# A change to a kernel

A Trainium2 kernel in raw Bass. Each change is traced through the code before it is run; then its result is given, and at the end why.

## The inputs

From the reference program:

~~~python
kernel_name = 'mk_flamingo_gated_d2_seqx_r2_8e8914'
~~~

The reference program's inputs, by name, type and shape:

~~~text
x: float32 [2, 2048, 512]
ctx_1024: float32 [2, 154, 512]
mask_Bx1xSxS2_ik1: int32 [2, 1, 2048, 154]
g_xattn: float32 [2]
g_ffn: float32 [2]
L0_xattn_wq: float32 [512, 512]
L0_xattn_wk: float32 [512, 512]
L0_xattn_wv: float32 [512, 512]
L0_xattn_wo: float32 [512, 512]
L0_xattn_bq: float32 [512]
L0_xattn_bk: float32 [512]
L0_xattn_bv: float32 [512]
L0_xattn_bo: float32 [512]
L0_ffn_gate_w: float32 [512, 64]
L0_ffn_shared_gate_w: float32 [512, 1]
L0_ffn_shared_gate_up_w: float32 [512, 2048]
L0_ffn_shared_down_w: float32 [1024, 512]
L0_ffn_expert_gate_up_w: float32 [64, 512, 512]
L0_ffn_expert_down_w: float32 [64, 256, 512]
L1_xattn_wq: float32 [512, 512]
L1_xattn_wk: float32 [512, 512]
L1_xattn_wv: float32 [512, 512]
L1_ffn_W_Q: float32 [512, 512]
L1_ffn_W_K: float32 [512, 512]
L1_ffn_W_O: float32 [512, 512]
L1_ffn_W_inv: float32 [512, 512]
L1_ffn_V_fwd: float32 [8, 512, 64]
L1_ffn_W_fwd: float32 [8, 512, 64]
L1_ffn_U_fwd: float32 [8, 512, 64]
L1_ffn_b_fwd: float32 [8, 512]
L1_ffn_V_inv: float32 [8, 512, 64]
L1_ffn_W_inv_exp: float32 [8, 512, 64]
L1_ffn_U_inv: float32 [8, 512, 64]
L1_ffn_b_inv: float32 [8, 512]
L1_ffn_router_w1: float32 [512, 512]
L1_ffn_router_b1: float32 [512]
L1_ffn_router_w2: float32 [8, 512]
L1_ffn_router_b2: float32 [8]
L1_ffn_alpha_bi: float32 []
L1_ffn_expert_bias: float32 [8]
~~~

## The kernel

This version passes the check below. Parts that the changes do not touch are left out, as marked.

~~~python
from contextlib import ExitStack
import concourse.bass as bass
from concourse import mybir
F32, F16, BF16 = mybir.dt.float32, mybir.dt.float16, mybir.dt.bfloat16
U32 = mybir.dt.uint32
ALU, ACT = mybir.AluOpType, mybir.ActivationFunctionType
AX = mybir.AxisListType
P = 128
D = 512
KT = D // P
BATCH, SEQ, CTX = 2, 2048, 154
T = BATCH * SEQ
BLK = 512
TPB = BLK // P
NBB = SEQ // BLK
HEADS, HD = 16, 32
HH = HEADS // 2
REM = CTX - P
HG = P // HD
E, TOPK, CAP = 64, 8, 256
SLOTS = E * CAP
EI = 256
IS = 1024
FB = IS // P
RH, KE, RR = 512, 8, 64
KR = KE * RR
WS = 256.0
EPS = 1e-5
BIG = 65536.0
EPL = 16
class Engine:
    def __init__(self, eng, sem):
        self.eng, self.sem, self.n = eng, sem, 0
    def mark(self, ins):
        ins.then_inc(self.sem, 1)
        self.n += 1
        return (self.sem, self.n)
    def need(self, *tokens):
        for sem, value in tokens:
            self.eng.wait_ge(sem, value)
class Port:
    def __init__(self, sem):
        self.sem, self.n = sem, 0
    def mark(self, ins):
        ins.then_inc(self.sem, 16)
        self.n += 16
        return (self.sem, self.n)
class SoftPort:
    def __init__(self, sem, per_turn):
        self.sem, self.per_turn, self.n, self.base = sem, per_turn, 0, 0
    def turn(self, g):
        self.base = g * self.per_turn
    def mark(self, ins):
        ins.then_inc(self.sem, 16)
        self.n += 16
        return (self.sem, self.base + self.n)
class Ring:
    def __init__(self, bufs):
        self.bufs = bufs
        self.reset()
    def reset(self):
        self.free, self.was, self.at = [()] * len(self.bufs), [()] * len(self.bufs), 0
    def take(self):
        i = self.at % len(self.bufs)
        self.at += 1
        free = self.free[i]
        assert free is not None, "taken before its last user gave it back"
        self.was[i], self.free[i] = free, None
        return self.bufs[i], i, free
    def give(self, i, *tokens):
        self.free[i] = tokens
class Core:
    def __init__(self, nc, ctx):
        self.nc, self.ctx = nc, ctx
        self.sems, self.ports, self.soft = [], [], []
        self.engines = []
        for name, engine in (("tensor", nc.tensor), ("scalar", nc.scalar), ("vector", nc.vector),
                             ("gpsimd", nc.gpsimd), ("sync", nc.sync)):
            sem = ctx.enter_context(nc.semaphore(f"s_{name}"))
            self.engines.append(Engine(engine, sem))
            self.sems.append(sem)
        self.pe, self.act, self.vec, self.pool, self.sp = self.engines
        self.idle = ctx.enter_context(nc.sbuf_tensor("idle", [P, 2], F32))
        nc.gpsimd.memset(self.idle[:, :], 0.0)
    def port(self, name):
        sem = self.ctx.enter_context(self.nc.semaphore(name))
        self.sems.append(sem)
        self.ports.append(Port(sem))
        return self.ports[-1]
    def soft_port(self, name, per_turn):
        self.soft.append(SoftPort(self.ctx.enter_context(self.nc.semaphore(name)), per_turn))
        return self.soft[-1]
    def meet(self):
        for p in self.ports:
            if p.n:
                self.sp.need((p.sem, p.n))
        for p in self.soft:
            if p.n:
                assert p.n == p.per_turn
                self.pool.need((p.sem, p.base + p.n))
        if any(p.n for p in self.soft):
            self.nc.gpsimd.tensor_tensor(self.idle[:, 0:1], self.idle[:, 1:2], self.idle[:, 1:2], ALU.add)
        self.nc.all_engine_barrier()
        for sem in self.sems:
            self.nc.sync.sem_clear(sem)
        self.nc.all_engine_barrier()
        for e in self.engines:
            e.n = 0
        for p in self.ports + self.soft:
            p.n = 0
def split3(c, out, lhs, rhs, ks, start=True, stop=True):
    n = len(ks)
    for i, k in enumerate(ks):
        for j, (a, b) in enumerate(((0, 0), (0, 1), (1, 0))):
            mm = c.nc.tensor.matmul(out, lhs(a, k), rhs(b, k), start=start and i == 0 and j == 0,
                                    stop=stop and i == n - 1 and j == 2)
    return mm
def load_split(c, stage, port, dst, src, after=(), dst_free=()):
    c.sp.need(*after)
    got = port.mark(c.nc.sync.dma_start(stage, src))
    c.act.need(got, *dst_free)
    hi = c.act.mark(c.nc.scalar.activation(dst(0), stage, ACT.Copy, scale=WS))
    c.vec.need(hi, got)
    return (c.vec.mark(c.nc.vector.scalar_tensor_tensor(dst(1), stage, WS, dst(0), ALU.mult, ALU.subtract)),)
class NormBuffers:
    def __init__(self, c, ctx, tag, banks, turned=2, nx=3):
        nc = c.nc
        sb = lambda n, s, d: ctx.enter_context(nc.sbuf_tensor(f"{tag}_{n}", s, d))
# ... lines 129 to 138 left out
    def reset(self):
        for r in (self.x, self.z, self.zs, self.zT):
            r.reset()
def load_tokens(c, nb, src, row):
    x, i, free = nb.x.take()
    c.sp.need(*free)
    got = nb.px[i].mark(c.nc.sync.dma_start(
        x[:, :, :], src[bass.ds(row, BLK), :].rearrange("(t p) d -> p t d", p=P)))
    return x, i, got
def statistics(c, K, nb, w):
    nc, x = c.nc, w["x"]
    c.vec.need(w["got"])
    for t in range(TPB):
        tok = c.vec.mark(nc.vector.bn_stats(nb.stats[:, t, :], x[:, t, :]))
    c.vec.need(tok)
    for t in range(TPB):
        tok = c.vec.mark(nc.vector.bn_aggr(nb.mv[:, t, :], nb.stats[:, t, :]))
    c.act.need(tok)
    sd = c.act.mark(nc.scalar.activation(nb.sd[:, :], nb.mv[:, :, 1], ACT.Sqrt, bias=K.eps[:, 0:1]))
    c.vec.need(sd)
    w["rstd"] = c.vec.mark(nc.vector.reciprocal(nb.rstd[:, :], nb.sd[:, :]))
def high_half(c, nb, w, t):
    nc = c.nc
    z, i, free = nb.z.take()
    c.vec.need(w["rstd"], *free)
    w["x_done"] = c.vec.mark(nc.vector.tensor_scalar(z[:, :], w["x"][:, t, :], nb.mv[:, t, 0:1],
                                                     nb.rstd[:, t:t + 1], ALU.subtract, ALU.mult))
    zs, j, free = nb.zs.take()
    c.act.need(w["x_done"], *free)
    w["high", t] = (z, i, zs, j, c.act.mark(nc.scalar.copy(zs[:, 0, :], z[:, :])))
def low_half(c, nb, w, t, low):
    z, i, zs, j, hi = w["high", t]
    low.need(hi)
    lo = low.mark(low.eng.tensor_tensor(zs[:, 1, :], z[:, :], zs[:, 0, :], ALU.subtract))
    nb.z.give(i, lo)
    w["zs", t] = (zs, j, lo)
def halves(c, nb, w, t, low):
    high_half(c, nb, w, t)
    low_half(c, nb, w, t, low)
# ... lines 178 to 183 left out
    bank, bi, free = nb.banks.take()
# ... lines 185 to 197 left out
def place(h):
    return (h % HG) * (HH // HG) + h // HG
class Consts:
    pass
def constants(c, ctx, I):
    nc, K = c.nc, Consts()
    sb = lambda n, s, d: ctx.enter_context(nc.sbuf_tensor(n, s, d))
    K.id32, K.id16, K.eps = sb("id32", [P, P], F32), sb("id16", [P, P], F16), sb("eps", [P, 1], F32)
    K.gates, K.tg, K.tgw = sb("gates", [P, 4], F32), sb("tg", [P, 4], F32), sb("tgw", [P, 4], F32)
    pg = c.port("gates_in")
    tok = c.pool.mark(nc.gpsimd.memset(K.id32[:, :], 0.0))
    c.pool.need(tok)
    tok = c.pool.mark(nc.gpsimd.affine_select(out=K.id32[:, :], in_=K.id32[:, :], compare_op=ALU.not_equal,
                                              fill=1.0, base=0, pattern=[[-1, P]], channel_multiplier=1))
    c.vec.need(tok)
    c.vec.mark(nc.vector.tensor_copy(K.id16[:, :], K.id32[:, :]))
    c.vec.mark(nc.vector.memset(K.eps[:, :], EPS))
    for i, g in enumerate((I["g_xattn"], I["g_ffn"])):
        got = pg.mark(nc.sync.dma_start(K.gates[:, 2 * i:2 * i + 2],
                                        g.rearrange("(a n) -> a n", a=1).broadcast_to([P, 2])))
        c.sp.need(got)
    c.act.need(got)
    tok = c.act.mark(nc.scalar.activation(K.tg[:, :], K.gates[:, :], ACT.Tanh))
    c.vec.need(tok)
# ... lines 222 to 224 left out
def attention(c, K, I, layer, src, dst, R=None, oute=None):
    nc = c.nc
    L0 = layer == 0
    with ExitStack() as ctx:
        sb = lambda n, s, d: ctx.enter_context(nc.sbuf_tensor(f"at{layer}_{n}", s, d))
        port = lambda n: c.port(f"at{layer}_{n}")
        gen = Ring([ctx.enter_context(nc.psum_tensor(f"at{layer}_g{i}", [P, 512], F32)) for i in range(2)])
        trp = Ring([ctx.enter_context(nc.psum_tensor(f"at{layer}_t{i}", [P, 512], F32)) for i in range(2)])
        S = ctx.enter_context(nc.psum_tensor(f"at{layer}_S", [P, HH, 256], F32))
# ... lines 234 to 237 left out
        V = sb("V", [P, HEADS, P], F32)
        VR = sb("VR", [P, KT, P], F32)
        qT = Ring([sb(f"qT{i}", [P, KT, BLK], F32) for i in range(2)])
        s = Ring([sb(f"s{i}", [P, HH, CTX], F32) for i in range(3 if L0 else 2)])
        prob = Ring([sb(f"p{i}", [P, HH * (P + HD)], F32) for i in range(2)])
        pT = Ring([sb(f"pT{i}", [P, HH + 2, BLK], F32) for i in range(2)])
# ... lines 244 to 250 left out
        pv.mark(nc.sync.dma_start(wv[:, :, :], wv_d))
        if L0:
            wo = sb("wo", [P, 2, KT, D], F16)
            oT = Ring([sb(f"oT{i}", [P, 2, KT, BLK], F16) for i in range(1)])
# ... lines 255 to 262 left out
            with nc.allow_non_contiguous_dma(reason="biases by head dim, once"):
                for dstb, n in ((bq, "bq"), (bk, "bk")):
                    got = pb.mark(nc.sync.dma_start(dstb[:, :], I[f"L0_xattn_{n}"].rearrange("(k p) -> p k", p=P)))
            for dstb, n in ((bv, "bv"), (bo, "bo")):
                got = pb.mark(nc.sync.dma_start(dstb[:, :], I[f"L0_xattn_{n}"].rearrange("(a n) -> a n", a=1)
                                                .broadcast_to([P, D])))
            c.vec.need(got)
            c.vec.mark(nc.vector.tensor_scalar(bqs[:, :], bq[:, :], HD ** -0.5, None, ALU.mult))
            c.vec.mark(nc.vector.tensor_scalar(tbo[:, :], bo[:, :], K.tg[:, 0:1], None, ALU.mult))
        else:
            oF = Ring([sb(f"oF{i}", [P, KT, BLK], F32) for i in range(1)])
        turned_ctx = sb("ctx", [P, KT, CTX + P], F32) if L0 else oF.bufs[0]
        kctx, rctx = turned_ctx[:, :, 0:CTX], turned_ctx[:, :, CTX:CTX + P]
        c.vec.mark(nc.vector.memset(V[:, :, :], 0.0))
        c.vec.mark(nc.vector.memset(VR[:, :, :], 0.0))
        for b in prob.bufs:
            c.pool.mark(nc.gpsimd.memset(b[:, :], 0.0))
        if not L0:
            rb = ReturnBuffers(c, ctx)
        c.meet()
        with nc.Fori(0, BATCH) as g:
            for r in (gen, trp, qT, s, prob, pT, mx, sm, rs, *((oT, lim) if L0 else (oF,))):
                r.reset()
            nrm.reset()
            if not L0:
                rb.turn(g)
            gotc = pc.mark(nc.sync.dma_start(kctx[:, :, :], I["ctxT"][bass.ds(g, 1), :, :]
                                             .rearrange("a (k p) n -> p (a k) n", p=P)))
            gotr = pr.mark(nc.sync.dma_start(rctx[:, :, :], I["ctxR"][bass.ds(g, 1), :, :]
                                             .rearrange("a (k p) n -> p (a k) n", p=P)))
            blocks = {}
            def load(b):
                row = g * SEQ + b * BLK
                x, xi, got = load_tokens(c, nrm, src, row)
                w = blocks[b] = dict(x=x, xi=xi, got=got, row=row, tile=g * (SEQ // P) + b * TPB)
                if L0:
                    c.sp.need(*mask_free[0])
                    w["mask"] = pm.mark(nc.sync.dma_start(limi[0][:, :, :], I["mask"][bass.ds(row, BLK), :]
                                                          .rearrange("(t p) n -> p t n", p=P)))
            mask_free = [()]
            def limits(b):
                l, li, free = lim.take()
                c.vec.need(blocks[b]["mask"], *free)
                a = c.vec.mark(nc.vector.tensor_scalar(l[:, :, :], limi[0][:, :, :], 0.0, None, ALU.not_equal))
                mask_free[0] = (a,)
                c.vec.need(a)
                a = c.vec.mark(nc.vector.tensor_scalar(l[:, :, :], l[:, :, :], 1e30, -1e30, ALU.mult, ALU.add))
                c.vec.need(a)
                a = c.vec.mark(nc.vector.tensor_scalar(l[:, :, :], l[:, :, :], 100.0, None, ALU.add))
                blocks[b]["m"] = (l, li, a)
            def gather_returns_begin(b):
                begin_returns(c, R, rb, blocks[b])
            def gather_returns(b, t):
                gather_tile(c, rb, oute, blocks[b], t)
            def add_returns(b, t):
                add_tile(c, rb, blocks[b], t)
            def stats(b):
                statistics(c, K, nrm, blocks[b])
            def prepare_low(b, t):
                low_half(c, nrm, blocks[b], t, c.vec)
            def turn_z(b, t):
                turn_tile(c, K, nrm, blocks[b], t)
            def prepare(b, t):
                w = blocks[b]
                high_half(c, nrm, w, t)
                w["x_ready"] = w["x_done"]
                if L0:
                    c.pool.need(w["x_done"])
                    w["x_ready"] = c.pool.mark(nc.gpsimd.tensor_tensor(w["x"][:, t, :], w["x"][:, t, :],
                                                                       tbo[:, :], ALU.add))
            def project(b, m):
                w = blocks[b]
                if m == 0:
                    w["q"], w["qi"], free = qT.take()
                    c.act.need(*free)
                    c.pe.need(*w["turned"])
                bank, bi, free = gen.take()
                c.pe.need(*free)
                mm = split3(c, bank[:, :], lambda h, k: wq[:, h, k, m * P:(m + 1) * P],
                            lambda h, k: w["zT"][:, h, k, :], range(KT))
                tok = c.pe.mark(mm)
                c.act.need(tok)
                sc = HD ** -0.5 / WS
                if L0:
                    out = c.act.mark(nc.scalar.activation(w["q"][:, m, :], bank[:, :], ACT.Identity,
                                                          bias=bqs[:, m:m + 1], scale=sc))
                else:
                    out = c.act.mark(nc.scalar.activation(w["q"][:, m, :], bank[:, :], ACT.Copy, scale=sc))
                gen.give(bi, out)
                w["q_ready", m] = out
                if m == KT - 1:
                    nrm.zT.give(w["zi"], tok)
            score_free = [()]
            def scores(b, u, t):
                w = blocks[b]
                c.pe.need(w["q_ready", 2 * u + 1], *score_free[0])
                for h in range(HH):
                    o, m = HD * (h % HG), 2 * u + h // HG
                    mm = nc.tensor.matmul(S[:, place(h), 0:CTX], w["q"][o:o + HD, m, t * P:(t + 1) * P],
                                          KTn[o:o + HD, m, :], start=True, stop=True)
                tok = c.pe.mark(mm)
                if (u, t) == (1, TPB - 1):
                    qT.give(w["qi"], tok)
                sb_, si, free = s.take()
                (c.vec if L0 else c.act).need(*free)
                mxb, mi, free = mx.take()
                c.vec.need(*free)
# ... lines 370 to 373 left out
                c.vec.need(tok)
                if L0:
                    l, li, lt = w["m"]
                    c.vec.need(lt)
# ... lines 378 to 390 left out
            def exponentials(v):
                c.act.need(v["neg"])
                for h in range(HH):
                    v["ex"] = c.act.mark(nc.scalar.activation(
                        v["s"][:, h, :], v["s"][:, h, :] if L0 else S[:, h, 0:CTX], ACT.Exp,
                        bias=v["mx"][:, h:h + 1], accum_out=v["sm"][:, h:h + 1]))
                mx.give(v["mi"], v["ex"])
                if not L0:
                    score_free[0] = (v["ex"],)
            def probabilities(v):
                sb_, smb, rsb = v["s"], v["sm"], v["rs"]
                pb_, v["pi"], free = prob.take()
                c.pool.need(*free)
                v["p"] = pb_
                c.vec.need(v["ex"])
                r = c.vec.mark(nc.vector.reciprocal(rsb[:, :], smb[:, :]))
                sm.give(v["smi"], r)
                c.pool.need(r, v["ex"])
                main = pb_[:, 0:HH * P].rearrange("p (h n) -> p h n", h=HH)
                rem = pb_[:, HH * P:].rearrange("p (j r n) -> p r j n", r=HG, n=HD)
                srem = sb_[:, :, P:CTX].rearrange("p (r j) n -> p r j n", r=HG)
                rrem = rsb[:, :].rearrange("p (r j) -> p r j", r=HG)[:, :, :, None]
                nc.gpsimd.tensor_tensor(main, sb_[:, :, 0:P], rsb[:, :, None].broadcast_to([P, HH, P]), ALU.mult)
                tok = c.pool.mark(nc.gpsimd.tensor_tensor(rem[:, :, :, 0:REM], srem,
                                                          rrem.broadcast_to([P, HG, HH // HG, REM]), ALU.mult))
                s.give(v["si"], tok)
                rs.give(v["ri"], tok)
                v["p_ready"] = tok
            def turn(v):
                if v["t"] == 0:
                    blocks[v["b"]]["pT", v["u"]] = (*pT.take(), [])
                c.pe.need(v["p_ready"])
                turn_keys(v, 0, c.act)
                turn_keys(v, 4, c.act)
            def turn_rest(v):
                tok = turn_keys(v, HH, c.vec)
                prob.give(v["pi"], tok)
            def turn_keys(v, j0, e):
# ... lines 429 to 442 left out
                return tok
            def values(b, u, gi):
                w = blocks[b]
                ptb, pti, _, ready = w["pT", u]
                c.pe.need(v_ready[0], *ready)
                if (u, gi) == (0, 0):
                    w["o"], w["oi"], free = (oT if L0 else oF).take()
                    c.act.need(*free)
                    c.vec.need(*(oT if L0 else oF).was[w["oi"]])
                    w["o_ready"] = []
                grp = 2 * u + gi
                bank, bi, free = gen.take()
                c.pe.need(*free)
                for j in range(HG):
                    nc.tensor.matmul(bank[:, :], V[:, grp * HG + j, :],
                                     ptb[:, place(gi * HG + j), :],
                                     start=(j == 0), stop=False)
                tok = c.pe.mark(nc.tensor.matmul(bank[:, :], VR[:, grp, :], ptb[:, HH + gi, :],
                                                 start=False, stop=True))
                c.act.need(tok)
                if L0:
                    hi = c.act.mark(nc.scalar.copy(w["o"][:, 0, grp, :], bank[:, :]))
                    c.vec.need(hi)
                    out = c.vec.mark(nc.vector.tensor_tensor(w["o"][:, 1, grp, :], bank[:, :],
                                                             w["o"][:, 0, grp, :], ALU.subtract))
                else:
                    out = c.act.mark(nc.scalar.copy(w["o"][:, grp, :], bank[:, :]))
                gen.give(bi, out)
                w["o_ready"].append(out)
                if gi == 1:
                    pT.give(pti, tok)
            def finish(b, tiles):
# ... lines 475 to 477 left out
                for t in tiles:
                    bank, bi, free = gen.take()
                    c.pe.need(*free)
                    if L0:
                        mm = split3(c, bank[:, :], lambda h, k: w["o"][:, h, k, t * P:(t + 1) * P],
                                    lambda h, k: wo[:, h, k, :], range(KT))
# ... lines 484 to 489 left out
                    out = c.vec.mark(nc.vector.scalar_tensor_tensor(
                        x[:, t, :], bank[:, :], K.tgw[:, 0:1] if L0 else K.tg[:, 1:2], x[:, t, :],
                        ALU.mult, ALU.add))
                    gen.give(bi, out)
                if TPB - 1 not in tiles:
                    return
                (oT if L0 else oF).give(w["oi"], tok)
                c.sp.need(out)
                st = pst[xi].mark(nc.sync.dma_start(
# ... lines 499 to 503 left out
            for m in range(KT):
# ... lines 505 to 510 left out
                c.vec.need(tok)
                if L0:
                    out = c.vec.mark(nc.vector.tensor_scalar(KTn[:, m, :], bank[:, 0:CTX], bk[:, m:m + 1],
                                                             None, ALU.add))
                else:
                    out = c.vec.mark(nc.vector.tensor_copy(KTn[:, m, :], bank[:, 0:CTX]))
                gen.give(bi, out)
            c.pe.need(out)
            def value_rows(rem):
                bank, bi, free = gen.take()
                c.pe.need(*free)
                for k in range(KT):
                    mm = nc.tensor.matmul(bank[:, :], rctx[:, k, :] if rem else kctx[:, k, 0:P], wv[:, k, :],
                                          start=(k == 0), stop=(k == KT - 1))
                tok = c.pe.mark(mm)
                c.vec.need(tok)
                for h in range(HG):
                    rows = slice(HD * h, HD * h + HD) if rem else slice(0, P)
                    o = (VR[rows, :, HD * h:HD * h + HD] if rem else
                         V[:, :, :].rearrange("p (g h) n -> p g h n", h=HG)[:, :, h, HD * h:HD * h + HD])
                    i_ = bank[:, :].rearrange("p (g h n) -> p g h n", g=KT, h=HG)[rows, :, h, :]
                    if L0:
                        b_ = bv[:, :].rearrange("p (g h n) -> p g h n", g=KT, h=HG)[rows, :, h, :]
                        out = c.vec.mark(nc.vector.tensor_tensor(o, i_, b_, ALU.add))
                    else:
                        out = c.vec.mark(nc.vector.tensor_copy(o, i_))
                gen.give(bi, out)
                v_ready[0] = out
            v_ready = [()]
            UPB = 2 * TPB
            lag = 1 if L0 else 0
            order = {prepare_low: 0, turn_z: 2, prepare: 3}
            units = [(b, u, t) for b in range(NBB) for u in range(2) for t in range(TPB)]
            steps = len(units) + 9
            tasks = {n: [] for n in range(-1, steps)}
            def plan(n, f, *args):
                tasks[max(n, -1)].append((f, args))
            plan(1, value_rows, 0)
            plan(2, value_rows, 1)
            for b in range(NBB):
                n = b * UPB
                if b:
                    plan(n - 13, load, b)
                if L0:
                    plan(n - 7, limits, b)
                else:
                    plan(n - 13, gather_returns_begin, b)
                    for t in range(TPB):
                        plan(n + (-13, -12, -10, -9)[t], gather_returns, b, t)
                        plan(n + (-11, -10, -9, -8)[t], add_returns, b, t)
                ready = n - (7 if L0 else 4)
                plan(ready - 4, stats, b)
                for t in range(0, TPB, 2):
                    for at, f in ((-3, prepare), (-2, prepare_low), (-2, turn_z)):
                        for t_ in (t, t + 1):
                            plan(ready + at + t // 2, f, b, t_)
                for m in range(KT):
                    plan(n + ((-7, -7, -6, -6) if L0 else (-4, -2, 0, 2))[m], project, b, m)
                for u in range(2):
                    for gi in range(2):
                        plan(n + TPB * (u + 1) + 2 + lag + gi * (1 if L0 else 2), values, b, u, gi)
                for t in range(TPB):
                    plan(n + UPB + (5 + t // 2 if L0 else 5), finish, b, [t])
            for f, args in tasks[-1]:
                f(*args)
            v = {}
            for n in range(steps):
                if n - lag - 1 in v:
                    probabilities(v[n - lag - 1])
                if n < len(units):
                    v[n] = scores(*units[n])
                if n - lag - 2 in v:
                    turn(v[n - lag - 2])
                if n - lag in v:
                    exponentials(v[n - lag])
                for f, args in sorted(tasks[n], key=lambda job: order.get(job[0], 1)):
                    f(*args)
                if n - lag - 2 in v:
                    turn_rest(v[n - lag - 2])
            c.meet()
class Routing:
    def __init__(self, nc, ctx):
        sb = lambda n, s, d: ctx.enter_context(nc.sbuf_tensor(n, s, d))
        self.slots = sb("slots", [P, T // P, TOPK], U32)
        self.weights = sb("weights", [P, T // P, TOPK], F32)
def shared_and_route(c, K, I, R, src, dst, zrows, ids):
    nc = c.nc
    with ExitStack() as ctx:
        sb = lambda n, s, d: ctx.enter_context(nc.sbuf_tensor(f"sh_{n}", s, d))
        port = lambda n: c.port(f"sh_{n}")
        ps = lambda n, s: ctx.enter_context(nc.psum_tensor(f"sh_{n}", s, F32))
        gen = Ring([ps(f"g{i}", [P, 512]) for i in range(3)])
        gu = Ring([ps(f"gu{i}", [P, 2, 512]) for i in range(2)])
        LG = ps("LG", [P, TPB, E + 1])
        nrm = NormBuffers(c, ctx, "sh", gen)
        wgu, wdn = sb("wgu", [P, 2, KT, 2 * IS], F16), sb("wdn", [P, 2, FB, D], F16)
        wgt = sb("wgt", [P, 2, KT, E + 1], F16)
        actT = sb("actT", [P, 2, FB, BLK], F16)
        act32 = Ring([sb(f"a{i}", [P, BLK], F32) for i in range(2)])
        silu = Ring([sb(f"si{i}", [P, BLK], F32) for i in range(2)])
        stage = nrm.x.bufs
        pst, pz, psc = [port(f"st{i}") for i in range(3)], port("z"), [c.soft_port(f"sh_sc{i}", 16 * TPB * TOPK * NBB // 2) for i in range(2)]
        pzs = [port(f"zs{i}") for i in range(2)]
        tri, ones = sb("tri", [P, P], BF16), sb("ones", [P, P], BF16)
# ... lines 615 to 620 left out
        M = sb("M", [P, TPB, E], BF16)
        top, idx, idxf = sb("top", [P, TPB, TOPK], F32), sb("idx", [P, TPB, TOPK], U32), sb("idxf", [P, TPB, TOPK], F32)
        mx, sm, rs = sb("mx", [P, TPB], F32), sb("sm", [P, TPB], F32), sb("rs", [P, TPB], F32)
        w8, slot, far = sb("w8", [P, TPB, TOPK], F32), sb("slot", [P, TPB, E], F32), sb("far", [P, TPB, E], F32)
        eq, slotk = sb("eq", [P, TPB, TOPK, E], F32), sb("slotk", [P, TPB, TOPK], F32)
        kept = sb("kept", [P, TPB, TOPK], F32)
        slotu = Ring([sb(f"su{i}", [P, TPB, TOPK], U32) for i in range(2)])
        sg = sb("sg", [P, TPB], F32)
        wgu_d = I["L0_ffn_shared_gate_up_w"].rearrange("(k p) n -> p k n", p=P)
# ... lines 630 to 634 left out
        used = [()] * len(stage)
        for n, (src_, piece) in enumerate(pieces):
            i = n % len(stage)
            used[i] = load_split(c, stage[i][:, :, 0:src_.shape[-1]], pst[i], piece, src_, after=used[i])
        a = c.pool.mark(nc.gpsimd.memset(one32[:, :], 1.0))
        c.pool.need(a)
        a = c.pool.mark(nc.gpsimd.affine_select(out=one32[:, :], in_=one32[:, :], compare_op=ALU.is_gt, fill=0.0,
                                                base=0, pattern=[[1, P]], channel_multiplier=-1))
        b = c.pool.mark(nc.gpsimd.iota(iexpi[:, :], pattern=[[CAP, E]], base=0, channel_multiplier=0))
        b = c.pool.mark(nc.gpsimd.iota(toki[:, :], pattern=[[P, TPB]], base=0, channel_multiplier=1))
        c.vec.need(a, b)
        c.vec.mark(nc.vector.tensor_copy(tri[:, :], one32[:, :]))
# ... lines 647 to 655 left out
        with nc.Fori(0, BATCH) as g:
# ... lines 657 to 662 left out
            def load(b):
                row = g * SEQ + b * BLK
                x, xi, got = load_tokens(c, nrm, src, row)
                blocks[b] = dict(x=x, xi=xi, got=got, row=row)
            def keep_rows(b, t):
                w = blocks[b]
                halves(c, nrm, w, t, c.vec)
                zs, j, lo = w["zs", t]
                c.sp.need(lo)
                w["stored", t] = pzs[j].mark(nc.sync.dma_start(
                    zrows[bass.ds(w["row"] + t * P, P), :], zs[:, :, :].rearrange("p h d -> p (h d)")))
            def turn_rows(b, t):
                turn_tile(c, K, nrm, blocks[b], t, stored=(blocks[b]["stored", t],))
            def logits(b):
                w = blocks[b]
                c.pe.need(*w["turned"], *held["LG"])
                for t in range(TPB):
                    mm = split3(c, LG[:, t, :], lambda h, k: w["zT"][:, h, k, t * P:(t + 1) * P],
                                lambda h, k: wgt[:, h, k, :], range(KT))
                w["logits"] = c.pe.mark(mm)
            def choose(b):
# ... lines 684 to 707 left out
                c.vec.need(a, e2)
                c.vec.mark(v.tensor_tensor(w8[:, :, :], top[:, :, :], rs[:, :, None].broadcast_to([P, TPB, TOPK]),
                                           ALU.mult))
                a = c.vec.mark(v.tensor_scalar(sg[:, :], sg[:, :], 1.0, None, ALU.add))
# ... lines 712 to 715 left out
            def positions(b):
# ... lines 717 to 739 left out
                held["pos"] = (d,)
                shape = [P, TPB, TOPK, E]
                a = c.vec.mark(v.tensor_tensor(eq[:, :, :, :], iexp[:, None, None, :].broadcast_to(shape),
                                               idxf[:, :, :, None].broadcast_to(shape), ALU.is_equal))
# ... lines 744 to 753 left out
                tl = bass.ds(g * (SEQ // P) + b * TPB, TPB)
                c.vec.mark(v.tensor_copy(R.slots[:, tl, :], slotk[:, :, :]))
                c.vec.mark(v.tensor_copy(tk[:, :], tokf[:, :]))
                a = c.vec.mark(v.tensor_copy(su[:, :, :], slotk[:, :, :]))
# ... lines 758 to 760 left out
                c.vec.need(k)
                k = c.vec.mark(v.tensor_tensor(R.weights[:, tl, :], w8[:, :, :], kept[:, :, :], ALU.mult))
                held["route"] = (k, tok)
                c.pool.need(a)
                for t in range(TPB):
                    for j in range(TOPK):
                        s_ = psc[si].mark(nc.gpsimd.indirect_dma_start(
                            ids, bass.IndirectOffsetOnAxis(su[:, t, j:j + 1], 0), tk[:, t:t + 1], None,
                            bounds_check=SLOTS - 1, oob_is_err=False))
# ... lines 770 to 796 left out
            def low(b):
                a_, ai, hi, f = blocks[b]["a"]
                c.vec.need(hi)
                lo = c.vec.mark(nc.vector.tensor_tensor(actT[:, 1, f, :], a_[:, :], actT[:, 0, f, :], ALU.subtract))
                act32.give(ai, lo)
                blocks[b]["lo"] = lo
# ... lines 803 to 827 left out
            choose(0)
            for b in range(NBB):
                nxt = b + 1 < NBB
                if nxt:
                    load(b + 1)
# ... lines 833 to 850 left out
def experts(c, K, I, zrows, ids, oute):
    nc = c.nc
    with ExitStack() as ctx:
        sb = lambda n, s, d: ctx.enter_context(nc.sbuf_tensor(f"ex_{n}", s, d))
        port = lambda n: c.port(f"ex_{n}")
        ps = lambda n, s: ctx.enter_context(nc.psum_tensor(f"ex_{n}", s, F32))
        NS = CAP // P
        EK = EI // P
        tr = Ring([ps(f"t{i}", [P, 512]) for i in range(2)])
        gu = Ring([ps(f"gu{i}", [P, 2, 512]) for i in range(2)])
        ob = Ring([ps(f"o{i}", [P, 512]) for i in range(2)])
        rows, idxu = sb("rows", [P, P], F32), sb("idxu", [P, E * NS], U32)
        cols = sb("cols", [P, EPL * NS], U32)
        st1 = Ring([sb(f"w1_{i}", [P, KT, 2 * EI], F32) for i in range(3)])
# ... lines 865 to 872 left out
        p1, p2 = [port(f"w1{i}") for i in range(3)], [port(f"w2{i}") for i in range(3)]
        px, po, pi = [c.soft_port(f"ex_x{i}", 16 * EPL * NS // 4) for i in range(4)], [port(f"o{i}") for i in range(2)], port("ids")
        got = pi.mark(nc.sync.dma_start(rows[:, :], ids.rearrange("(r n) a -> r (n a)", r=P)))
        c.pe.need(got)
        bank, _, free = tr.take()
        c.pe.need(*free)
        tok = c.pe.mark(nc.tensor.transpose(bank[:, 0:P], rows[:, :], K.id32[:, :]))
        c.vec.need(tok)
        c.vec.mark(nc.vector.tensor_copy(idxu[:, :], bank[:, 0:P]))
        c.meet()
        with nc.Fori(0, E // EPL) as g:
# ... lines 884 to 889 left out
            def fetch(e):
# ... lines 891 to 902 left out
                for s in range(NS):
                    x, xi, free = xg.take()
                    c.pool.need(*free)
                    c.pool.need(ci)
                    n = e * NS + s
                    gx = px[xi].mark(nc.gpsimd.indirect_dma_start(
                        x[:, :, :, :].rearrange("p h k n -> p (h k n)"), None, zrows,
                        bass.IndirectOffsetOnAxis(cols[:, n:n + 1], 0)))
# ... lines 911 to 931 left out
            def turn_rows(e):
                q = ex[e]
                xt, q["xti"], xT_free = xT.take()
                q["xT"], q["xTr"] = xt, []
                for s, (x, xi, gx) in enumerate(q["x"]):
                    bank, bi, free = tr.take()
                    c.pe.need(gx, *free)
# ... lines 939 to 950 left out
            def up(e):
                q = ex[e]
                bank, bi, free = gu.take()
                c.pe.need(*q["xTr"], *q["w1r"], *free)
                for f in range(2 * EK):
                    mm = split3(c, bank[:, f // EK, (f % EK) * CAP:(f % EK + 1) * CAP],
                                lambda h, k: q["w1"][:, h, k, f * P:(f + 1) * P],
                                lambda h, k: q["xT"][:, h, k, :], range(KT))
                q["up"] = tok = c.pe.mark(mm)
                w1.give(q["j1"], tok)
                xT.give(q["xti"], tok)
                q["bank"], q["bi"] = bank, bi
            def activate(e):
# ... lines 964 to 966 left out
                G, U = (q["bank"][:, j, :].rearrange("p (k n) -> p k n", k=EK) for j in range(2))
# ... lines 968 to 982 left out
            def down(e):
                q = ex[e]
                c.pe.need(q["aTr"], q["w2r"])
                o, oi, free = o32.take()
                c.act.need(*free)
                for s in range(NS):
                    bank, bi, free = ob.take()
                    c.pe.need(*free)
                    mm = split3(c, bank[:, :], lambda h, k: q["aT"][:, h, k, s * P:(s + 1) * P],
                                lambda h, k: q["w2"][:, h, k, :], range(EK))
                    tok = c.pe.mark(mm)
                    c.act.need(tok)
                    out = c.act.mark(nc.scalar.activation(o[:, s, :], bank[:, :], ACT.Copy, scale=1.0 / WS))
                    ob.give(bi, out)
                w2.give(q["j2"], tok)
                aT.give(q["ati"], tok)
                c.sp.need(out)
                st = po[oi].mark(nc.sync.dma_start(
                    oute[bass.ds((g * EPL + e) * CAP, CAP), :].rearrange("(s p) d -> p s d", p=P), o[:, :, :]))
                o32.give(oi, st)
            fetch(0)
            fetch(1)
            split_weights(0)
            turn_rows(0)
            fetch(2)
            up(0)
            split_weights(1)
            turn_rows(1)
            activate(0)
            for e in range(EPL):
                if e + 1 < EPL:
                    up(e + 1)
                if e + 3 < EPL:
                    fetch(e + 3)
                if e + 2 < EPL:
                    split_weights(e + 2)
                    turn_rows(e + 2)
                if e + 1 < EPL:
                    activate(e + 1)
                down(e)
            c.meet()
class ReturnBuffers:
    def __init__(self, c, ctx):
        nc = c.nc
        sb = lambda n, s, d: ctx.enter_context(nc.sbuf_tensor(f"rt_{n}", s, d))
        self.rows = Ring([sb(f"g{i}", [P, TOPK, D], F32) for i in range(2)])
        self.slots, self.weights = sb("at", [P, TPB, TOPK], U32), sb("w", [P, TPB, TOPK], F32)
        self.ports = [c.soft_port(f"rt_p{i}", 16 * TOPK * TPB * NBB // 2) for i in range(2)]
        for b in self.rows.bufs:
            c.vec.mark(nc.vector.memset(b[:, :, :], 0.0))
    def turn(self, g):
        self.rows.reset()
        self.gathered, self.added = (), ()
        for q in self.ports:
            q.turn(g)
def begin_returns(c, R, rb, w):
    nc = c.nc
    c.vec.need(*rb.gathered, *rb.added)
    w["slots"] = c.vec.mark(nc.vector.tensor_copy(rb.slots[:, :, :], R.slots[:, bass.ds(w["tile"], TPB), :]))
    w["weights"] = c.vec.mark(nc.vector.tensor_copy(rb.weights[:, :, :], R.weights[:, bass.ds(w["tile"], TPB), :]))
def gather_tile(c, rb, oute, w, t):
    buf, bi, free = rb.rows.take()
    c.pool.need(w["slots"], *free)
    for k in range(TOPK):
        tok = rb.ports[bi].mark(c.nc.gpsimd.indirect_dma_start(
            buf[:, k, :], None, oute, bass.IndirectOffsetOnAxis(rb.slots[:, t, k:k + 1], 0),
            bounds_check=SLOTS - 1, oob_is_err=False))
    rb.gathered = (tok,)
    w["rows", t] = (buf, bi, tok)
def add_tile(c, rb, w, t):
    x = w["x"]
    buf, bi, tok = w["rows", t]
    c.vec.need(w["got"], w["weights"], tok)
    for k in range(TOPK):
        a = c.vec.mark(c.nc.vector.scalar_tensor_tensor(x[:, t, :], buf[:, k, :], rb.weights[:, t, k:k + 1],
                                                        x[:, t, :], ALU.mult, ALU.add))
        c.vec.need(a)
    rb.rows.give(bi, a)
    rb.added = (a,)
def fused_experts(c, K, I, src, dst):
    nc = c.nc
    PS = 1.0 / 64.0
    with ExitStack() as ctx:
        sb = lambda n, s, d: ctx.enter_context(nc.sbuf_tensor(f"fe_{n}", s, d))
        port = lambda n: c.port(f"fe_{n}")
        ps = lambda n, s: ctx.enter_context(nc.psum_tensor(f"fe_{n}", s, F32))
        gen = Ring([ps(f"g{i}", [P, 512]) for i in range(2)])
        trio = Ring([ps(f"p{i}", [P, 3, 512]) for i in range(2)])
        nrm = NormBuffers(c, ctx, "fe", gen)
        NJ = 2 * KR // P
        left, right = ([sb(f"{n}{i}", [P, 2, KT, KR], F16) for i in range(2)] for n in ("lf", "rt"))
        router = [sb(f"ro{i}", [P, 2, KT, RH], F16) for i in range(2)]
        up = sb("up", [P, 2, NJ, D], F16)
        cz = Ring([sb(f"cz{i}", [P, KT, BLK], F32) for i in range(2)])
        czs = sb("czs", [P, 2, KT, BLK], F16)
        h32 = Ring([sb(f"h{i}", [P, KT, BLK], F32) for i in range(2)])
        prodT = sb("prodT", [P, 2, NJ, BLK], F16)
        t32, p32, c32 = (Ring([sb(f"{n}{i}", [P, BLK], F32) for i in range(2)]) for n in ("t", "pp", "c"))
        r2 = sb("r2", [P, KT, KE], F32)
        b1 = sb("b1", [P, KT], F32)
        b2, b2x, alpha = sb("b2", [P, KE], F32), sb("b2x", [P, KE], F32), sb("alpha", [P, 1], F32)
        bo = sb("bo", [2 * KE, 2, D], F16)
        sel32, sel = sb("sel32", [2 * KE, NJ, P], F32), sb("sel", [2 * KE, NJ, P], F16)
        lg, ex = sb("lg", [P, TPB, 2, KE], F32), sb("exr", [P, TPB, 2, KE], F32)
        mx, sm, rs = (sb(n, [P, TPB, 2], F32) for n in ("mx", "sm", "rs"))
        wr = sb("wr", [P, TPB, 2, KE], F32)
        wT = Ring([sb(f"wT{i}", [2 * KE, 2, BLK], F16) for i in range(2)])
        ni, nf = sb("ni", [P, SEQ // P], mybir.dt.int32), sb("nf", [P, SEQ // P], F32)
        pst = [port(f"st{i}") for i in range(3)]
        psm = port("small")
        view = lambda n: I["L1_ffn_" + n].rearrange("(k p) m -> p k m", p=P)
        stages = Ring(nrm.x.bufs)
        spare = [b[:, :, :].bitcast(F16).rearrange("p k (h n) -> p h k n", h=2) for b in h32.bufs]
        wq, wk, inv, inv_q, inv_k = *nrm.zT.bufs, czs, prodT[:, :, 0:KT, :], prodT[:, :, KT:NJ, :]
        factors_ = Ring(spare)
        def fetch(name, buf, dst_free=(), width=D):
            stage, i, free = stages.take()
            used = load_split(c, stage[:, :, 0:width], nrm.px[i], lambda h: buf[:, h, :, 0:width], view(name),
                              after=free, dst_free=dst_free)
            stages.give(i, *used)
            return used
        def factor(name, width=D):
            b, i, free = factors_.take()
            return b, i, fetch(name, b, free, width)
# ... lines 1107 to 1117 left out
        def chain(lhs, lhs_in, rhs, rhs_in, out, after=()):
# ... lines 1119 to 1130 left out
            return tok, (lo,)
        into = lambda buf: lambda h, m: buf[:, h, m, :]
        chain(wq, q_in, w1, w1_in, into(router[0]))
        _, inv_q_in = chain(inv, inv_in, wq, (), into(inv_q))
        inv_read, inv_k_in = chain(inv, (), wk, k_in, into(inv_k))
        ahead = factor("V_fwd")
        tok, _ = chain(inv_q, inv_q_in, w1, (), into(router[1]))
        factors_.give(w1i, tok)
        f_, fi, f_in = ahead
        for name, lhs, lhs_in, dst_ in (("W_fwd", wq, (), left[0]), ("W_inv_exp", wk, (), right[0]),
# ... lines 1141 to 1146 left out
            f_, fi, f_in = ahead
        for i, (name, width) in enumerate((("U_inv", D), ("bT", P))):
            ahead = factor(name, width)
            tok, _ = chain(f_, f_in, wo, wo_in, lambda h, m: up[:, h, i * KT + m, :])
# ... lines 1151 to 1153 left out
        bank, bi, free = gen.take()
        c.pe.need(*bT_in, *free)
        tok = c.pe.mark(split3(c, bank[:, :], lambda h, k: bT[:, h, k, 0:P], lambda h, k: wo[:, h, k, :], range(KT)))
# ... lines 1157 to 1159 left out
        gen.give(bi, c.vec.mark(nc.vector.scalar_tensor_tensor(bo[:, 1, :], bank[0:2 * KE, :], PS / WS, bo[:, 0, :],
                                                               ALU.mult, ALU.subtract)))
        a = c.pool.mark(nc.gpsimd.memset(sel32[:, :, :], 1.0))
        c.pool.need(a)
        a = c.pool.mark(nc.gpsimd.affine_select(out=sel32[:, :, :], in_=sel32[:, :, :], compare_op=ALU.is_ge, fill=0.0,
                                                base=0, pattern=[[P, NJ], [1, P]], channel_multiplier=-RR))
        c.pool.need(a)
        a = c.pool.mark(nc.gpsimd.affine_select(out=sel32[:, :, :], in_=sel32[:, :, :], compare_op=ALU.is_ge, fill=0.0,
                                                base=RR - 1, pattern=[[-P, NJ], [-1, P]], channel_multiplier=RR))
        b_ = c.pool.mark(nc.gpsimd.iota(ni[:, :], pattern=[[P, SEQ // P]], base=1, channel_multiplier=1))
        c.vec.need(a, b_, sm_in)
        c.vec.mark(nc.vector.tensor_copy(sel[:, :, :], sel32[:, :, :]))
# ... lines 1172 to 1178 left out
        with nc.Fori(0, BATCH) as g:
# ... lines 1180 to 1183 left out
            def load(b):
                row_ = g * SEQ + b * BLK
                x, xi, got = load_tokens(c, nrm, src, row_)
                blocks[b] = dict(x=x, xi=xi, got=got, row=row_)
            def running(b):
                w = blocks[b]
# ... lines 1190 to 1202 left out
            def halve(b):
                w = blocks[b]
                c.act.need(w["scan"], *held["czs"])
                for k in range(KT):
                    hi = c.act.mark(nc.scalar.copy(czs[:, 0, k, :], w["cz"][:, k, :]))
                    c.pool.need(hi)
                    w["czs"] = c.pool.mark(nc.gpsimd.tensor_tensor(czs[:, 1, k, :], w["cz"][:, k, :],
                                                                   czs[:, 0, k, :], ALU.subtract))
                w["cz_used"] = (w["czs"],)
            def route(b):
# ... lines 1213 to 1217 left out
                for r in range(2):
# ... lines 1219 to 1229 left out
                    hidden.append((h_, hi_, a))
                for r, (h_, hi_, a) in enumerate(hidden):
                    bank, bi, free = gen.take()
                    c.pe.need(*free)
# ... lines 1234 to 1305 left out
            def weigh(b, j):
# ... lines 1307 to 1320 left out
                hi = c.act.mark(nc.scalar.copy(prodT[:, 0, j, :], p_[:, :]))
                c.pool.need(hi)
                lo = c.pool.mark(nc.gpsimd.tensor_tensor(prodT[:, 1, j, :], p_[:, :], prodT[:, 0, j, :], ALU.subtract))
                p32.give(pi, lo)
# ... lines 1325 to 1379 left out
def program(nc, I, out):
    scratch = lambda n, s, d: nc.dram_tensor(n, s, d, kind="Internal").ap()
    x1, xp, x3 = (scratch(n, (T, D), F32) for n in ("x1", "xp", "x3"))
    zrows, ids = scratch("zrows", (T, 2 * D), F16), scratch("ids", (SLOTS, 1), F32)
    oute = scratch("oute", (SLOTS, D), F32)
    with ExitStack() as ctx:
        c = Core(nc, ctx)
        K = constants(c, ctx, I)
        R = Routing(nc, ctx)
# ... lines 1389 to 1391 left out
        attention(c, K, I, 1, xp, x3, R=R, oute=oute)
# ... lines 1393 to 1420 left out
def kernel(**inputs):
    import concourse.bacc as _bacc
    from concourse.bass_utils import run_bass_kernel_spmd as _run
    nc = _bacc.Bacc("TRN2", target_bir_lowering=False, num_devices=1)
    arrays = layout(inputs)
    I = {n: nc.dram_tensor(n, v.shape, mybir.dt.from_np(v.dtype), kind="ExternalInput").ap()
         for n, v in arrays.items()}
    out = nc.dram_tensor("out", (T, D), F32, kind="ExternalOutput").ap()
    program(nc, I, out)
    r = _run(nc, [arrays], core_ids=[0])
    return r.results[0]["out"].reshape(BATCH, SEQ, D)
~~~

## The check

Each version is built for the chip and then run in the instruction-level simulator with its race detector on. The run must end, and the outputs must be finite and agree with the reference within bounds. A version can fail by a data race, a semaphore race, a deadlock, NaN or inf, wrong values, a read of memory that it has not written, or a refusal by the build. The simulator fills memory that was never written with NaN and refuses most reads of bytes that still belong to an earlier tile.

## Change 1, to the kernel above

~~~diff
--- before.py
+++ after.py
@@ -312,10 +312,10 @@
                 blocks[b]["m"] = (l, li, a)
             def gather_returns_begin(b):
                 begin_returns(c, R, rb, blocks[b])
-            def gather_returns(b, t):
-                gather_tile(c, rb, oute, blocks[b], t)
-            def add_returns(b, t):
-                add_tile(c, rb, blocks[b], t)
+            def gather_returns(b, t, ks):
+                gather_tile(c, rb, oute, blocks[b], t, ks)
+            def add_returns(b, t, ks):
+                add_tile(c, rb, blocks[b], t, ks)
             def stats(b):
                 statistics(c, K, nrm, blocks[b])
             def prepare_low(b, t):
@@ -556,16 +556,24 @@
                 else:
                     plan(n - 13, gather_returns_begin, b)
                     for t in range(TPB):
-                        plan(n + (-13, -12, -10, -9)[t], gather_returns, b, t)
-                        plan(n + (-11, -10, -9, -8)[t], add_returns, b, t)
-                ready = n - (7 if L0 else 4)
+                        if b < 2:
+                            if t < 2:
+                                plan(n - 9, gather_returns, b, t, range(TOPK))
+                            else:
+                                plan(n - 10 + t, gather_returns, b, t, range(TOPK))
+                            plan(n - 8 + t if b else -1, add_returns, b, t, range(TOPK))
+                            continue
+                        for half, ks in enumerate((range(TOPK // 2), range(TOPK // 2, TOPK))):
+                            plan(n - 13 + 2 * t + half, gather_returns, b, t, ks)
+                            plan(n - 12 + 2 * t + half, add_returns, b, t, ks)
+                ready = n - (7 if L0 else 1)
                 plan(ready - 4, stats, b)
                 for t in range(0, TPB, 2):
                     for at, f in ((-3, prepare), (-2, prepare_low), (-2, turn_z)):
                         for t_ in (t, t + 1):
                             plan(ready + at + t // 2, f, b, t_)
                 for m in range(KT):
-                    plan(n + ((-7, -7, -6, -6) if L0 else (-4, -2, 0, 2))[m], project, b, m)
+                    plan(n + ((-7, -7, -6, -6) if L0 else (-1, -1, 1, 3))[m], project, b, m)
                 for u in range(2):
                     for gi in range(2):
                         plan(n + TPB * (u + 1) + 2 + lag + gi * (1 if L0 else 2), values, b, u, gi)
@@ -1027,37 +1035,44 @@
         sb = lambda n, s, d: ctx.enter_context(nc.sbuf_tensor(f"rt_{n}", s, d))
         self.rows = Ring([sb(f"g{i}", [P, TOPK, D], F32) for i in range(2)])
         self.slots, self.weights = sb("at", [P, TPB, TOPK], U32), sb("w", [P, TPB, TOPK], F32)
-        self.ports = [c.soft_port(f"rt_p{i}", 16 * TOPK * TPB * NBB // 2) for i in range(2)]
+        self.ports = [[c.soft_port(f"rt_p{i}{h}", 16 * TOPK // 2 * TPB * NBB // 2) for h in range(2)]
+                      for i in range(2)]
         for b in self.rows.bufs:
             c.vec.mark(nc.vector.memset(b[:, :, :], 0.0))
     def turn(self, g):
         self.rows.reset()
         self.gathered, self.added = (), ()
-        for q in self.ports:
+        for q in self.ports[0] + self.ports[1]:
             q.turn(g)
 def begin_returns(c, R, rb, w):
     nc = c.nc
     c.vec.need(*rb.gathered, *rb.added)
     w["slots"] = c.vec.mark(nc.vector.tensor_copy(rb.slots[:, :, :], R.slots[:, bass.ds(w["tile"], TPB), :]))
     w["weights"] = c.vec.mark(nc.vector.tensor_copy(rb.weights[:, :, :], R.weights[:, bass.ds(w["tile"], TPB), :]))
-def gather_tile(c, rb, oute, w, t):
-    buf, bi, free = rb.rows.take()
-    c.pool.need(w["slots"], *free)
-    for k in range(TOPK):
-        tok = rb.ports[bi].mark(c.nc.gpsimd.indirect_dma_start(
+def gather_tile(c, rb, oute, w, t, ks):
+    if ks[0] == 0:
+        buf, bi, free = rb.rows.take()
+        c.pool.need(w["slots"], *free)
+        w["rows", t] = (buf, bi, {})
+    buf, bi, got = w["rows", t]
+    for k in ks:
+        half = k // (TOPK // 2)
+        got[half] = rb.ports[bi][half].mark(c.nc.gpsimd.indirect_dma_start(
             buf[:, k, :], None, oute, bass.IndirectOffsetOnAxis(rb.slots[:, t, k:k + 1], 0),
             bounds_check=SLOTS - 1, oob_is_err=False))
-    rb.gathered = (tok,)
-    w["rows", t] = (buf, bi, tok)
-def add_tile(c, rb, w, t):
+    rb.gathered = tuple(got.values())
+def add_tile(c, rb, w, t, ks):
     x = w["x"]
-    buf, bi, tok = w["rows", t]
-    c.vec.need(w["got"], w["weights"], tok)
-    for k in range(TOPK):
+    buf, bi, got = w["rows", t]
+    c.vec.need(w["got"], w["weights"])
+    for k in ks:
+        if k % (TOPK // 2) == 0:
+            c.vec.need(got[k // (TOPK // 2)])
         a = c.vec.mark(c.nc.vector.scalar_tensor_tensor(x[:, t, :], buf[:, k, :], rb.weights[:, t, k:k + 1],
                                                         x[:, t, :], ALU.mult, ALU.add))
         c.vec.need(a)
-    rb.rows.give(bi, a)
+    if ks[-1] == TOPK - 1:
+        rb.rows.give(bi, a)
     rb.added = (a,)
 def fused_experts(c, K, I, src, dst):
     nc = c.nc
~~~

### Trace

1. Diff, in order.
   - `gather_returns`/`add_returns` gain `ks`.
   - The layer-1 plan changes. Blocks 0 and 1 gather whole tiles, blocks 2 and 3 gather halves of four k. `ready` moves from n-4 to n-1, and project offsets become (-1,-1,1,3).
   - `ReturnBuffers.ports` becomes 2x2 soft ports, one per row buffer and half. `turn` walks all four.
   - `gather_tile` takes a row buffer only when `ks[0] == 0` and stores a dict of tokens. `rb.gathered` is that dict's values.
   - `add_tile` waits per half and gives the buffer only after k=7.

2. Port totals. `meet` asserts `p.n == p.per_turn`. The new constant is 16*8//2 = 64, times 4 = 256, times 4 = 1024, //2 = 512. Each port sees 8 tiles per turn (16 tiles alternating over two buffers) times 4 gathers times 16 = 512. Whole tiles of blocks 0 and 1 split as k//4, also 4 per half. The assertion holds, and base g*512 continues exactly from the previous turn's total. `turn` reaches `self.ports[0] + self.ports[1]`, all four.

3. Block 0, n=0. Everything at or below -1 lands in `tasks[-1]`, run in insertion order, unsorted. Sequence: begin(0); gather(0,0), add(0,0); gather(0,1), add(0,1); gather(0,2), add(0,2); gather(0,3), add(0,3). Takes are buffers 0,1,0,1, each given before the next take of it. Then stats (-5), prepare/low/turn for tiles 0,1 then 2,3, then project m=0 and m=1, all in -1. Projects 2 and 3 fall at steps 1 and 3. `load(0)` is not visible in the plan; its call lies in left-out lines, and the diff does not move it.

4. Block 1, n=8. load(1) and begin(1) go to -1, after all of block 0's work. gather(1,0) and gather(1,1): n-9 = -1, taking buffers 0 and 1. add(1,t) is at steps 0,1,2,3. gather(1,2) is at step 0, gather(1,3) at step 1. Is buffer 0 given before gather(1,2) takes it? Both have sort key 1 and the sort is stable. add(1,0) was inserted under t=0, before gather(1,2) under t=2, so the give comes first. At step 1, add(1,1) likewise precedes gather(1,3). No `free is not None` assertion fires.

5. Block 2, n=16. load(2) and begin(2) are at step 3, where add(1,3) also lies; add(1,3) was inserted earlier. Tile 0: gather halves at 3,4, add halves at 4,5. Tile 1: 5,6 and 6,7. Tile 2: 7,8 and 8,9. Tile 3: 9,10 and 10,11. Tile 2 takes buffer 0 at step 7 after the give at 5; tile 3 takes buffer 1 at 9 after the give at 7. Block 3, n=24: begin at 11, inserted behind block 2's last half at 11; its last half is at 19. Every add half follows the gather half it reads, so `got[k // 4]` always has its key.

6. Can `begin_returns` overwrite `rb.slots` while an indirect gather still reads them? It waits on `rb.gathered`, only the last tile's two halves. Earlier tiles of the block were each waited for on VectorE by `c.vec.need(got[...])` at k=0 and k=4, earlier in the same stream. For block 2, tokens of gather(1,3) cover both ports of buffer 1, and add(1,2) already waited for both ports of buffer 0. All slot readers have ended. `rb.weights` is read only by VectorE, and `c.vec.need(a)` follows each reader.

7. Does the second half gather miss a wait for the free buffer or slots? `c.pool.need(w["slots"], *free)` appears only with ks[0]==0. The second half is issued later on the same GpSimd stream, whose earlier waits have already passed. The buffer was freed as a whole after k=7 (`if ks[-1] == TOPK - 1`), so one wait covers all eight rows.

8. Can one DMA's increments satisfy another's wait? The Trainium skill's DMA page warns that in-flight DMAs sharing a semaphore can fill an intermediate count. Here port [0][0] after tile 0 stands at 64, and the wait is for 64, all four gathers. The next increment on that port belongs to tile 2, whose issue waits on the add token of tile 0, later than that wait. During add half 0, half 1 may be in flight, but on port [0][1] and on rows 4..7 of the buffer. Counts and bytes are disjoint.

9. Are x rows complete before statistics? Block 1: last add at 3, stats at 8-5=3. Blocks 2 and 3: last half at n-5, stats at n-5. In each case adds were inserted first, and the loop ends with `c.vec.need(a)`. Block 0 has the same sequence in -1. `bn_stats` therefore reads finished sums; add also waits on `w["got"]` before touching x.

10. Normalisation rings. Offsets are prepare n-4,n-3; low and turn n-3,n-2. At n-3 the sort runs low(0,1), turn(0,1), then prepare(2,3), the same relative pattern as before, shifted three steps. `turn_tile` is partly left out. project m=0 at n-1 follows the last turn at n-2. zT is given at n+3 by project m=3; the next block's first turn is at n+5, so even one buffer would serve. `nb.mv` is rewritten at n+3, after this block's prepares at n-3.

11. Queries. scores at step n needs `w["q_ready", 1]`, produced at n-1. For u=1 at step n+4 it needs `("q_ready", 3)`, produced in the tasks of n+3. One ScalarE count covers m=2 as well. Writes to q columns m=2,3 overlap reads of m=0,1 only, which are different bytes. qT: blocks 0 and 1 take at -1 and 7; block 0 is given by scores at step 7, and block 2 takes at 15.

12. x ring: load(b) stays at n-13 and finish at n+13, so its take/give order is untouched. gen is taken and given inside each project call, so moving those calls leaves none held. `values` at 6 still follows both `value_rows`, and the oF/ctx alias keeps its order.

13. Deadlock? Every wait names a token already returned by an earlier traced instruction, and each engine executes in trace order. The added VectorE waits on gathers point backwards too, so no cycle arises. SBUF does not grow; two semaphores are added, small against the 256 on the core, of which some are reserved.

14. Weighing. No key, ring, count or order was found broken. The riskiest new access is VectorE reading rows 0..3 of a buffer while gathers fill rows 4..7. It is closed by `c.vec.need(got[k // (TOPK // 2)])` on a separate port per half. Next is the same-step placement of the last add and stats, closed by stable insertion order. The residue is in the left-out parts of `turn_tile`, `turn_keys` and `finish`. The forecast is that the version passes.

Verdict before the run: it passes the check (chance of passing: 93 in 100).

### Result

The version passed the check.

## Why change 1 passed

A near version failed with a semaphore race:

~~~text
SemaphoreRace: DVE (I-10660) waits for semaphore $159 rt_p0 >= 576, which can be met by Pool (I-10591) (incremented it to 528), Pool (I-10594) (incremented it to 544), Pool (I-10597) (incremented it to 560), Pool (I-10600) (incremented it to 576) and also by Pool (I-10670) (incremented it to 592), Pool (I-10673) (incremented it to 608), Pool (I-10676) (incremented it to 624), Pool (I-10679) (incremented it to 640): on hardware the wait may pass after either.
~~~

From that version to this one:

~~~diff
--- before.py
+++ after.py
@@ -1036,5 +1036,6 @@
         self.rows = Ring([sb(f"g{i}", [P, TOPK, D], F32) for i in range(2)])
         self.slots, self.weights = sb("at", [P, TPB, TOPK], U32), sb("w", [P, TPB, TOPK], F32)
-        self.ports = [c.soft_port(f"rt_p{i}", 16 * TOPK * TPB * NBB // 2) for i in range(2)]
+        self.ports = [[c.soft_port(f"rt_p{i}{h}", 16 * TOPK // 2 * TPB * NBB // 2) for h in range(2)]
+                      for i in range(2)]
         for b in self.rows.bufs:
             c.vec.mark(nc.vector.memset(b[:, :, :], 0.0))
@@ -1042,5 +1043,5 @@
         self.rows.reset()
         self.gathered, self.added = (), ()
-        for q in self.ports:
+        for q in self.ports[0] + self.ports[1]:
             q.turn(g)
 def begin_returns(c, R, rb, w):
@@ -1053,17 +1054,19 @@
         buf, bi, free = rb.rows.take()
         c.pool.need(w["slots"], *free)
-    else:
-        buf, bi, _ = w["rows", t]
+        w["rows", t] = (buf, bi, {})
+    buf, bi, got = w["rows", t]
     for k in ks:
-        tok = rb.ports[bi].mark(c.nc.gpsimd.indirect_dma_start(
+        half = k // (TOPK // 2)
+        got[half] = rb.ports[bi][half].mark(c.nc.gpsimd.indirect_dma_start(
             buf[:, k, :], None, oute, bass.IndirectOffsetOnAxis(rb.slots[:, t, k:k + 1], 0),
             bounds_check=SLOTS - 1, oob_is_err=False))
-    rb.gathered = (tok,)
-    w["rows", t] = (buf, bi, tok)
+    rb.gathered = tuple(got.values())
 def add_tile(c, rb, w, t, ks):
     x = w["x"]
-    buf, bi, tok = w["rows", t]
-    c.vec.need(w["got"], w["weights"], tok)
+    buf, bi, got = w["rows", t]
+    c.vec.need(w["got"], w["weights"])
     for k in ks:
+        if k % (TOPK // 2) == 0:
+            c.vec.need(got[k // (TOPK // 2)])
         a = c.vec.mark(c.nc.vector.scalar_tensor_tensor(x[:, t, :], buf[:, k, :], rb.weights[:, t, k:k + 1],
                                                         x[:, t, :], ALU.mult, ALU.add))
~~~

The easiest place to break is block 2, tile 0, in the first split. `add_returns` for k 0..3 runs at step 4. `gather_returns` for k 4..7 is planned at step 4 too, and GpSimd issues it with no wait on that add, since `c.pool.need(w["slots"], *free)` stands only under `ks[0] == 0`.

In the near version both halves incremented one semaphore, `rt_p0`. Four earlier tiles on buffer 0 give 4 * 8 * 16 = 512. The first half then brings 528 to 576 and the second 592 to 640. VectorE's wait for 576 could be met by either group, exactly as the message lists.

In this version `rb.ports[bi][half].mark(` gives each half its own semaphore. At that point `ports[0][0]` goes from 256 to 320 and the wait is for 320, while the second half counts only on `ports[0][1]`. The next increments of `ports[0][0]` belong to tile 2, whose issue waits for the add that freed the buffer, which comes after this wait.

The rule comes from the message. The Trainium skill's DMA page gives the same one: two DMAs in flight on one semaphore can fill each other's count. The original kernel shared one port between all eight gathers, but waited only for the last token, and the next gathers into that buffer were held back by `*free`.

The trace in hindsight. The forecast was right. Step 8 decided it: it separates the halves by port and by rows, and orders tile 2's reuse behind the add; steps 2, 5 and 7 supply the totals, the schedule and the missing wait on the second half. Step 12 rests partly on left-out lines: the x ring's give and layer 1's buffer count are not printed. Step 10 leans on `turn_tile`, also unprinted, and step 3 on an unprinted `load(0)`. The pass settles those doubts for the simulator only; the chip was not run.

To carry over. When a group of DMAs on one semaphore is split so that a wait comes between the parts, check whether the later part's increments are ordered after that wait or after the increments that it counts; if they are ordered after neither, hold the later part back behind that wait, wait for the total of both parts, or give each part its own semaphore, as here, and then recount the per-turn totals and waits.
